# Two transformer layers with attention, ternary feed-forward and int8 projection

A Trainium2 kernel in raw Bass, and a series of changes to it. Each change is traced through the code, then its result is given.

The kernel keeps the activations of both sequence halves in `X` and runs a three-head attention, a ternary-weight feed-forward, a sixteen-head attention and an int8 product in turn. Each engine has its own instruction stream: PE multiplies and transposes into eight PSUM banks, ACT and DVE evacuate them as high and low parts, and Pool handles biases, `rstd` and further subtractions. `split_mm` forms each precise product from three matmuls over those parts. Layer 0 loops over six steps (`HALVES * H0`), and layer 1 over 32 windows whose per-engine order comes from `ORDERS` and `LAST`. Counted semaphores such as `s0_exp`, `pj0_done`, `z_free` and `o_free` order every hand-over of a buffer or bank between engines.

## The inputs

The reference program's inputs, by name, type and shape:

~~~text
L0_attn_x: float32 [2, 512, 256]
L0_attn_Wq: float32 [3, 256, 256]
L0_attn_Wk: float32 [3, 256, 256]
L0_attn_Wv: float32 [3, 256, 256]
L0_attn_fc_w: float32 [256, 256]
L0_attn_fc_b: float32 [256]
L0_ffn_W_up: float32 [1024, 256]
L0_ffn_W_gate: float32 [1024, 256]
L0_ffn_W_down: float32 [256, 1024]
L1_attn_W_Q: float32 [16, 256, 128]
L1_attn_W_K: float32 [16, 256, 128]
L1_attn_W_V: float32 [16, 256, 128]
L1_attn_W_O: float32 [16, 128, 256]
L1_attn_b_Q: float32 [16, 128]
L1_attn_b_K: float32 [16, 128]
L1_attn_b_V: float32 [16, 128]
L1_attn_b_O: float32 [256]
L1_ffn_weight: float32 [256, 256]
L1_ffn_bias: float32 [256]
~~~

## The kernel

This version passes the check below. Parts that the changes do not touch are left out, as marked.

~~~python
from contextlib import ExitStack
import concourse.bass as bass
from concourse import mybir
F32 = mybir.dt.float32
F32R = mybir.dt.float32r
BF16 = mybir.dt.bfloat16
ALU = mybir.AluOpType
ACT = mybir.ActivationFunctionType
AX = mybir.AxisListType
RADD = bass.bass_isa.ReduceOp.add
P = 128
D = 256
KD = D // P
HALVES = 2
SEQ = 512
CT = SEQ // P
TILES = HALVES * CT
EPS = 1e-5
H0 = 3
WARM = 8
DE = 1024
ECH = DE // P
FFN_STEPS = HALVES * ECH
H1 = 16
DH = 128
PAIRS = H1 // 2
WINDOWS = 2 * H1
QSCALE = float(1.0 / (DH ** 0.5))
MASKED = 1e30
HIGHEST = 3.0e38
W_COLS = KD * 2 * DH
PACK = 4 * W_COLS + 6
QMAX = 127.0
QMIN = -128.0
ROUND = 1.5 * 2.0 ** 23
def build(nc, x, wq0, wk0, wv0, fcT, fcb, wupT, wgateT, wdownT, pack1, bo1, qw, qb, out):
    ctx = ExitStack()
    with ctx:
        def sb(name, shape, dt=F32, where=ctx):
            return where.enter_context(nc.sbuf_tensor(name, shape, dt))
        def sem(name):
            return ctx.enter_context(nc.semaphore(name))
        X = sb("X", [P, TILES, D])
        XN = sb("XN", [P, CT, D])
# ... lines 45 to 108 left out
        XQT = sb("XQT", [P, TILES, KD, P], BF16)
        OUT = sb("OUT", [P, TILES, D])
# ... lines 111 to 116 left out
        SM = sb("SM", [P, 2, SEQ])
        PR = sb("PR", [P, CT, SEQ])
# ... lines 119 to 129 left out
        SIL = sb("SIL", [P, 3, SEQ], F32, memf)
        HID = sb("HID", [P, 3, SEQ], F32, memf)
# ... lines 132 to 138 left out
        bank = [ctx.enter_context(nc.psum_tensor(f"bank{i}", [P, 512], F32)) for i in range(8)]
# ... lines 140 to 175 left out
        block = ctx.enter_context(nc.Block())
        def steps(text):
            return [(step[0], int(step[1])) for step in text.split()]
        EVEN_PE = steps("T0 T1 S0 O0 T2 T3 S1 Q0 S2 O1 K1 A0 S3 V2")
        EVEN_ACT = steps("T0 T1 W2 S0 T2 T3 S1 Q0 S2 K1 A0 S3")
        EVEN_DVE = steps("T0 T1 S0 W2 O0 T2 T3 S1 Q0 S2 O1 R0 K1 S3 A0 R1")
        ODD_PE = steps("T0 T1 S0 Q0 T2 T3 S1 S2 K1 A0 S3 V2")
        ODD_ACT = steps("T0 T1 W2 S0 Q0 T2 T3 S1 S2 K1 A0 S3")
        ODD_DVE = steps("T0 T1 S0 W2 Q0 T2 T3 S1 S2 R0 K1 S3 A0 R1")
        ORDERS = {"pe": (EVEN_PE, ODD_PE), "act": (EVEN_ACT, ODD_ACT), "dve": (EVEN_DVE, ODD_DVE)}
        LAST = {"pe": {WINDOWS - 2: steps("T0 T1 S0 S1 O0 S2 T2 T3 S3 O1"),
                       WINDOWS - 1: steps("T0 T1 B0 T2 A0 T3 O0 A1 O1 I0 I1")},
                "act": {WINDOWS - 2: steps("T0 T1 S0 S1 T2 S2 T3 W2 S3"),
                        WINDOWS - 1: steps("T0 T1 B0 T2 A0 T3 A1 X0 I0 I1")},
                "dve": {WINDOWS - 4: steps("T0 T1 S0 W2 O0 T2 T3 S1 L0 Q0 S2 O1 L1 R0 K1 S3 A0 R1 L2"),
                        WINDOWS - 3: steps("T0 T1 S0 W2 N0 Q0 T2 T3 S1 N1 S2 R0 K1 N2 S3 A0 R1 N3"),
                        WINDOWS - 2: steps("T0 T1 S0 S1 X0 S2 T2 R0 T3 W2 S3 O0 R1 X1 X2 O1"),
                        WINDOWS - 1: steps("T0 T1 B0 T2 A0 T3 X3 O0")}}
        HALF_OF = [b for _ in range(PAIRS - 2) for b in range(HALVES)] + [0, 0, 1, 1]
        PAIR_OF = [p for p in range(PAIRS - 2) for _ in range(HALVES)] + [PAIRS - 2, PAIRS - 1] * 2
        FIRST_GROUP = [PAIR_OF.index(p) for p in range(PAIRS)]
        def place(w):
            return PAIR_OF[w // 2], HALF_OF[w // 2], w % 2
        def loads_v(w):
            return w % 2 == 0 and w // 2 + 1 in FIRST_GROUP[1:]
        def loads_k(w):
            return w % 2 == 1 and (w + 3) // 2 in FIRST_GROUP[1:]
        def window_work(engine, w):
            for kind, c in LAST[engine].get(w, ORDERS[engine][w % 2]):
                if w == 0 and kind == "O":
                    continue
                yield kind, c
        LN_BANKS = {0: (0, 1), 1: (6, 7), 2: (0, 1), 3: (0, 1), 4: (0, 1), 5: (6, 7)}
        GF_USES = 2 * H0
        def y_use(s, j):
            return GF_USES + (j if s == 0 else 2 + 6 * (s - 1) + CT + j)
        def v_use(s, m):
            return GF_USES + 2 + 6 * s + m
        def pj0_bank(use):
            return bank[3 + use % 3]
        QUANTISED = ((0, CT), (CT, CT + 2), (CT + 2, TILES))
        Y_BANKS = (1, 0, 1, 0, 2, 1, 3, 0)
        def q_bank(t, n=1):
            k = (0, 1, 6, 4)[t // 2]
            return bank[k][:].bitcast(BF16)[:, t % 2 * D:(t % 2 + n) * D]
        GROUPS = ((0, CT), (CT, CT + 2), (CT + 2, TILES))
        def out_bank(g, r):
            last_groups = {WINDOWS // 2 - 2: 0, WINDOWS // 2 - 1: 5}
            return bank[last_groups.get(g, 7) if r == 1 else 7]
        def split_mm(pe, dst, a_hi, a_lo, b_hi, b_lo, first, last, share=False):
            pe.matmul(dst, a_hi, b_hi, start=first, stop=False, skip_group_check=share)
            pe.matmul(dst, a_hi, b_lo, start=False, stop=False, skip_group_check=share)
            return pe.matmul(dst, a_lo, b_hi, start=False, stop=last, skip_group_check=share)
        def half_cols(b, c=0, n=CT):
            return slice(b * SEQ + c * P, b * SEQ + (c + n) * P)
        @block.sync
        def _(sp):
# ... lines 233 to 239 left out
            sp.dma_start(X[:, CT:TILES, :], x[1].rearrange("(c p) d -> p c d", p=P)).then_inc(ld_x[1], 16)
            for dst, row in ((fcb_bc, fcb), (bo_bc, bo1), (qb_bc, qb)):
                sp.dma_start(dst[:], row.rearrange("(a d) -> a d", a=1).to_broadcast([P, D])).then_inc(ld_bias, 16)
            sp.dma_start(qw_sb[:], qw.rearrange("(k p) d -> p k d", p=P)).then_inc(ld_qw, 16)
# ... lines 244 to 254 left out
            for ready, count, t0, t1 in stores:
                sp.wait_ge(ready, count)
                rows = slice(t0 % CT * P, (t0 % CT + t1 - t0) * P)
                sp.dma_start(out[t0 // CT, rows, :].rearrange("(c p) d -> p c d", p=P),
                             OUT[:, t0:t1, :]).then_inc(st_out, 16)
            sp.wait_ge(st_out, 16 * len(stores))
        @block.tensor
        def _(pe):
            def layernorm_turn(k):
                b = k % 2
                b0, b1 = LN_BANKS[k]
                for c in range(CT):
                    pe.wait_ge(ln_norm, CT * k + c + 1)
                    for j, bk in enumerate((b0, b1)):
                        mm = pe.transpose(bank[bk][:, c * P:(c + 1) * P], XN[:, c, j * P:(j + 1) * P], ident[:])
                mm.then_inc(xt_psum, 1)
# ... lines 271 to 294 left out
            def int8_weights():
                pe.wait_ge(qw_diag, 1)
                for j in range(KD):
                    mm = pe.matmul(bank[6][:, j * P:(j + 1) * P], ones[:], diag[:, j, :], start=True, stop=True)
                mm.then_inc(qw_psum, 1)
                pe.wait_ge(qw_diag, 2)
                turned = bank[7][:].bitcast(BF16)
                for o in range(KD):
                    for d in range(KD):
                        mm = pe.transpose(turned[:, d * D + o * P:d * D + (o + 1) * P],
                                          wq_b[:, o, d * P:(d + 1) * P], ident_b[:])
                mm.then_inc(qw_psum, 1)
            def project_y(s):
                b, h = divmod(s, H0)
                pe.wait_ge(xt_lo, 2 * (b + 1))
                for j in range(KD):
                    use = y_use(s, j)
# ... lines 312 to 316 left out
                    mm.then_inc(pj0_psum, 1)
            def scores0(s, m):
                b, h = divmod(s, H0)
                i = CT * s + m
                if i >= 3:
                    pe.wait_ge(s0_exp, i - 2)
                for k in range(KD):
                    mm = split_mm(pe, bank[i % 3][:], XT_hi[:, k, half_cols(b, m, 1)], XT_lo[:, k, half_cols(b, m, 1)],
                                  Y_hi[:, k, :], Y_lo[:, k, :], k == 0, k == KD - 1)
                mm.then_inc(s0_psum, 1)
            def values0(s, m):
                b, h = divmod(s, H0)
                use = v_use(s, m)
                pe.wait_ge(pj0_done, use - 2)
                for k in range(KD):
                    mm = split_mm(pe, pj0_bank(use)[:, 0:D], XT_hi[:, k, half_cols(b, m, 1)],
                                  XT_lo[:, k, half_cols(b, m, 1)], GF_hi[:, H0 + h, k, :], GF_lo[:, H0 + h, k, :],
                                  k == 0, k == KD - 1)
                mm.then_inc(pj0_psum, 1)
            def attend0(s):
                b, h = divmod(s, H0)
                if s == 0:
                    pe.wait_ge(xt_lo, 4)
                elif h == 0:
                    pe.wait_ge(qw_done, 2)
                for m in range(CT):
                    pe.wait_ge(e0_lo, CT * s + m + 1)
                    pe.wait_ge(pj0_done, v_use(s, m) + 1)
                    for c in range(CT):
                        mm = split_mm(pe, bank[6 + c // 2][:, (c % 2) * D:(c % 2 + 1) * D],
                                      E0_hi[:, m, c * P:(c + 1) * P], E0_lo[:, m, c * P:(c + 1) * P],
                                      V0_hi[:, m, :], V0_lo[:, m, :],
                                      h == 0 and m == 0 and c % 2 == 0, h == H0 - 1 and m == CT - 1, share=True)
                if h == H0 - 1:
                    mm.then_inc(o0_psum, 1)
            steps0 = HALVES * H0
            project_y(0)
            for s in range(steps0):
                if s == 0:
                    values0(0, 0)
                pe.wait_ge(pj0_done, y_use(s, KD - 1) + 1)
                for m in range(CT):
                    scores0(s, m)
                    if m >= 2 and (s, m) != (0, 2):
                        values0(s, m - 2)
                for m in range(2, CT):
                    values0(s, m)
                if s == 0:
                    layernorm_turn(1)
                if s == H0:
                    pe.wait_ge(x_added, CT)
                    int8_weights()
                if s + 1 < steps0:
                    project_y(s + 1)
                else:
                    pe.wait_ge(s0_exp, CT * steps0)
                    layernorm_turn(2)
                attend0(s)
            def up_gate(q):
                b, e = divmod(q, ECH)
                if e == 0:
                    pe.wait_ge(xt_lo, 4 + 2 * (b + 1))
                for sem_free, weights, first_bank, signal in (
                        (silu_done, T_up, 2, up_psum), (prod_done, T_gate, 4, gate_psum)):
# ... lines 381 to 474 left out
            def project_out(g, r):
# ... lines 476 to 480 left out
                elif g == WINDOWS // 2 - 1:
                    pe.wait_ge(z_free, WINDOWS + 2)
                pe.wait_ge(o_free, 2 * g + r + (out_bank(g, r) is bank[7]))
                for i in range(2):
                    cols = slice((2 * r + i) * P, (2 * r + i + 1) * P)
# ... lines 486 to 488 left out
                mm.then_inc(o_psum, 1)
            def int8_turn(t0, t1):
                for t in range(t0, t1):
                    pe.wait_ge(q_ready, t + 1)
                    for k in range(KD):
                        mm = pe.transpose(q_bank(t)[:, k * P:(k + 1) * P], XQ_b[:, t, k * P:(k + 1) * P], ident_b[:])
                    mm.then_inc(qt_psum, 1)
            def int8_product(t0, t1):
                for t in range(t0, t1):
                    pe.wait_ge(qt_done, CT if t < CT else t + 1)
                    if t >= 2:
                        pe.wait_ge(y_scaled, min(t - 1, CT))
# ... lines 501 to 504 left out
            def window(w):
                p = PAIR_OF[w // 2]
                for kind, c in window_work("pe", w):
                    if kind == "T":
                        turn(w, c)
                    elif kind == "S":
                        scores(w + 1, c)
                    elif kind == "A" and w < WINDOWS - 1:
                        attend(w)
                    elif kind == "A":
                        attend_half(c)
                    elif kind == "B":
                        attend(w - 1)
                    elif kind == "V":
                        pe.wait_ge(wa_pool, 2 * PAIR_OF[w // 2 + 1] + 2)
                        project_v(w + 2)
                    elif kind == "O":
                        project_out(w // 2 - (w < WINDOWS - 1), c)
                    elif kind in "QK":
                        q = PAIR_OF[w // 2 + 1]
                        pe.wait_ge(wa_dve, 2 * q + 1 + c)
                        if kind == "K":
                            pe.wait_ge(wa_pool, 2 * q + 1)
                        elif w == 0:
                            pe.wait_ge(z_free, 1)
                            pe.wait_ge(o_free, 1)
                        project_qk(w + 2, c)
                    elif kind == "I" and c == 0:
                        int8_turn(0, CT)
                    elif kind == "I":
                        int8_product(0, CT)
            pe.wait_ge(wa_dve, 2)
            pe.wait_ge(wa_pool, 2)
            pe.wait_ge(xt_lo, 10)
            for which in range(2):
                project_qk(0, which)
# ... lines 541 to 557 left out
        def _(act):
# ... lines 559 to 561 left out
            act.dma_start(fcT_sb[:], fcT.rearrange("(k p) o -> p k o", p=P)).then_inc(ld_fc, 16)
            def layernorm_hi(k):
                b = k % 2
                act.wait_ge(xt_psum, k + 1)
                for j, bk in enumerate(LN_BANKS[k]):
                    act.copy(XT_hi[:, j, half_cols(b)], bank[bk][:]).then_inc(xt_hi, 1)
            for g in range(GF_USES):
                act.wait_ge(pj0_psum, g + 1)
                act.mul(GF_hi[:, g, :, :].rearrange("p k e -> p (k e)"), pj0_bank(g)[:],
                        1.0 / D ** 0.5 if g < H0 else 1.0 / H0).then_inc(pj0_hi, 1)
                if g == H0 + 1:
                    layernorm_hi(0)
            def y_hi(s):
                for j in range(KD):
                    use = y_use(s, j)
                    act.wait_ge(pj0_psum, use + 1)
                    act.copy(Y_hi[:, j, :], pj0_bank(use)[:]).then_inc(pj0_hi, 1)
            y_hi(0)
            for s in range(HALVES * H0):
                def exp0(m):
                    i = CT * s + m
                    act.wait_ge(s0_max, i + 1)
                    if s > 0:
                        act.wait_ge(e0_lo, CT * (s - 1) + m + 1)
                    act.activation(E0[:, m, :], bank[i % 3][:], ACT.Exp, bias=nmax0[:, m:m + 1], scale=1.0,
                                   accum_out=sum0[:, m:m + 1]).then_inc(s0_exp, 1)
                def v_hi(m):
                    use = v_use(s, m)
                    act.wait_ge(pj0_psum, use + 1)
                    act.wait_ge(r0, CT * s + m + 1)
                    act.activation(V0_hi[:, m, :], pj0_bank(use)[:, 0:D], ACT.Copy,
                                   scale=rec0[:, m:m + 1]).then_inc(pj0_hi, 1)
                for m in range(CT):
                    if m == CT - 1:
                        v_hi(0)
                        v_hi(1)
                    exp0(m)
                for m in range(2, CT):
                    v_hi(m)
                if s == 0:
                    layernorm_hi(1)
                if s + 1 < HALVES * H0:
                    y_hi(s + 1)
            def silu(q):
                act.wait_ge(up_psum, q + 1)
                if q >= 3:
                    act.wait_ge(prod_done, q - 2)
                act.activation(SIL[:, q % 3, :], bank[2 + q % 2][:], ACT.Silu, scale=tscale[:, 0:1]).then_inc(silu_done, 1)
            def hidden_hi(q):
                act.wait_ge(prod_done, q + 1)
                if q >= 3:
                    act.wait_ge(down_done, q - 2)
                act.copy(HID_hi[:, q % 3, :], HID[:, q % 3, :]).then_inc(hid_hi, 1)
            act.wait_ge(consts, 1)
            act.activation(table[:], neg_half[:, 0:1], ACT.Silu).then_inc(table_set, 1)
            layernorm_hi(2)
            act.wait_ge(t_step, 2)
            for q in range(FFN_STEPS):
# ... lines 620 to 666 left out
            def int8_turned(g):
                for t in range(*QUANTISED[g], 2):
                    act.wait_ge(qt_psum, t + 2)
                    act.copy(XQT[:, t:t + 2, :, :].rearrange("p t k n -> p (t k n)"), q_bank(t, 2)).then_inc(qt_done, 2)
            act.wait_ge(wa_dve, 2)
            for which in range(3):
# ... lines 673 to 685 left out
            def window(w):
                p = PAIR_OF[w // 2]
                for kind, c in window_work("act", w):
                    if kind == "T":
                        probs_hi(w, c)
                    elif kind == "S":
                        exp1(w + 1, c)
                    elif kind == "A" and w < WINDOWS - 1:
                        act.wait_ge(bv_ready, p + 1)
                        z_high(w)
                    elif kind == "A":
                        z_high_half(c)
                    elif kind == "B":
                        z_high(w - 1)
                    elif kind in "QK":
                        act.wait_ge(wa_dve, 2 * PAIR_OF[w // 2 + 1] + 1 + c)
                        project_hi(w + 2, c)
                    elif kind == "W":
                        if w == 0:
                            layernorm_hi(5)
                        project_hi(w + 1, c)
                    elif kind == "X":
                        quantised(0)
                    elif kind == "I" and c == 0:
                        int8_turned(0)
                    elif kind == "I":
                        scale_tokens()
# ... lines 713 to 718 left out
        def _(pool):
# ... lines 720 to 730 left out
            def rstd(k, c0=0, c1=CT):
                pool.wait_ge(ln_var, k + 1 + (c0 > 0))
                pool.tensor_tensor(ln_rs[:, c0:c1], ln_ve[:, c0:c1], neg_half[:, c0:c1], ALU.pow).then_inc(ln_rstd, 1)
            def add_bias(k, bias, c0=0, c1=CT):
                b = k % 2
                pool.wait_ge(ln_norm, CT * k + c1)
                for c in range(c0, c1):
                    t = CT * b + c
                    pool.tensor_tensor(X[:, t, :], X[:, t, :], bias[:], ALU.add).then_inc(x_biased, 1)
            rstd(0)
            pool.wait_ge(ld_bias, 48)
            rstd(1)
            add_bias(0, fcb_bc)
            add_bias(1, fcb_bc)
            for s in range(HALVES * H0):
                for m in range(CT):
                    pool.wait_ge(e0_hi, CT * s + m + 1)
                    pool.tensor_tensor(E0_lo[:, m, :], E0[:, m, :], E0_hi[:, m, :], ALU.subtract).then_inc(e0_lo, 1)
                    if s == H0 + 1 and m == 1:
                        rstd(2)
                if s == 1:
                    pool.wait_ge(t_abs, 3)
                    nc.gpsimd.partition_all_reduce(w_sum[:], w_abs[:], P, RADD).then_inc(t_sum, 1)
            def split_a(p, i):
                pool.wait_ge(wa_hi, 3 * p + i + 1)
                pool.tensor_tensor(W_lo[p % 2][:, i, :, :].rearrange("p k e -> p (k e)"),
                                   stage[:, i * W_COLS:(i + 1) * W_COLS],
                                   W_hi[p % 2][:, i, :, :].rearrange("p k e -> p (k e)"), ALU.subtract).then_inc(wa_pool, 1)
            def split_b(p):
                pool.wait_ge(wb_dve, p + 1)
                pool.tensor_tensor(WO_lo[p % 2][:].rearrange("p h o -> p (h o)"), stage[:, 3 * W_COLS:4 * W_COLS],
                                   WO_hi[p % 2][:].rearrange("p h o -> p (h o)"), ALU.subtract).then_inc(wb_pool, 1)
# ... lines 763 to 767 left out
            for q in range(FFN_STEPS):
# ... lines 769 to 779 left out
                if q >= FFN_STEPS - CT:
                    add_bias(4, bo_bc, q - FFN_STEPS + CT, q - FFN_STEPS + CT + 1)
            def normalise(w, part):
                pool.wait_ge(s_rec, 2 * w + part + 1)
                if part == 0:
                    pool.tensor_tensor(PR[:, 0, 0:P], PR[:, 0, 0:P], rec1[:, 0:1].to_broadcast([P, P]),
                                       ALU.mult).then_inc(p_norm, 1)
                    for c in range(1, CT - 1):
                        pool.tensor_scalar(PR[:, c, 0:(c + 1) * P], PR[:, c, 0:(c + 1) * P], rec1[:, c:c + 1], 1.0,
                                           ALU.mult, ALU.mult).then_inc(p_norm, 1)
                else:
                    pool.tensor_tensor(PR[:, CT - 1, 0:P], PR[:, CT - 1, 0:P],
                                       rec1[:, CT - 1:CT].to_broadcast([P, P]), ALU.mult)
                    pool.tensor_scalar(PR[:, CT - 1, P:SEQ], PR[:, CT - 1, P:SEQ], rec1[:, CT - 1:CT], 1.0,
                                       ALU.mult, ALU.mult).then_inc(p_norm, 1)
            def window(w):
                if loads_v(w):
                    split_a(PAIR_OF[(w + 2) // 2], 2)
                    split_b(PAIR_OF[(w + 2) // 2])
                normalise(w + 1, 0)
                normalise(w + 1, 1)
                if w == WINDOWS - 4:
                    rstd(6)
                if loads_k(w):
                    split_a(PAIR_OF[(w + 3) // 2], 1)
            rstd(5)
            normalise(0, 0)
            normalise(0, 1)
            add_bias(5, bo_bc)
            split_b(0)
            for w in range(WINDOWS - 1):
                window(w)
            add_bias(6, qb_bc)
            rstd(7, 0, 2)
            rstd(7, 2, CT)
            for t in range(CT):
                pool.wait_ge(y_scaled, t + 1)
                pool.tensor_tensor(OUT[:, t, :], OUT[:, t, :], ws_bc[:], ALU.mult).then_inc(y_weighted, 1)
            add_bias(7, qb_bc, 0, 2)
            add_bias(7, qb_bc, 2, CT)
        @block.vector
        def _(dve):
            def ln_statistics(k, c0=0, c1=CT):
                b = k % 2
                for c in range(c0, c1):
                    dve.bn_stats(ln_st[:, c, :], X[:, CT * b + c, :]).then_inc(ln_stats, 1)
            def ln_variance(k, c0=0, c1=CT):
                dve.wait_ge(ln_stats, CT * k + c1)
                for c in range(c0, c1):
                    dve.bn_aggr(ln_mv[:, c, :], ln_st[:, c, :]).then_inc(ln_aggr, 1)
                dve.wait_ge(ln_aggr, CT * k + c1)
                dve.tensor_scalar(ln_ve[:, c0:c1], ln_mv[:, c0:c1, 1], EPS, None, ALU.add).then_inc(ln_var, 1)
            def ln_normalise(k, c0=0, c1=CT, part=0):
                b = k % 2
                dve.wait_ge(ln_rstd, k + 1 + part)
                for c in range(c0, c1):
                    dve.tensor_scalar(XN[:, c, :], X[:, CT * b + c, :], ln_mv[:, c, 0:1], ln_rs[:, c:c + 1],
                                      ALU.subtract, ALU.mult).then_inc(ln_norm, 1)
            def layernorm_lo(k, signals=(xt_lo, xt_lo)):
                b = k % 2
                for j, bk in enumerate(LN_BANKS[k]):
                    dve.wait_ge(xt_hi, 2 * k + j + 1)
                    dve.tensor_tensor(XT_lo[:, j, half_cols(b)], bank[bk][:], XT_hi[:, j, half_cols(b)],
                                      ALU.subtract).then_inc(signals[j], 1)
            def int8_weights(step):
                if step == 0:
                    dve.wait_ge(ld_qw, 16)
                    dve.tensor_reduce(qam[:], qw_sb[:], AX.X, ALU.max, apply_absolute_value=True).then_inc(qw_step, 1)
                elif step == 1:
                    dve.wait_ge(qw_step, 1)
                    dve.tensor_scalar(qws[:], qam[:], 1e-8, 1.0 / QMAX, ALU.max, ALU.mult).then_inc(qw_step, 1)
                    dve.wait_ge(qw_step, 2)
                    dve.reciprocal(qinv[:], qws[:]).then_inc(qw_step, 1)
                    for k in range(KD):
                        last = dve.tensor_scalar(diag[:, k, :], ident[:], qws[:, k:k + 1], None, ALU.mult)
                    last.then_inc(qw_diag, 1)
                elif step == 2:
                    dve.wait_ge(qw_step, 3)
                    for k in range(KD):
                        dve.tensor_scalar(qw_sb[:, k, :], qw_sb[:, k, :], qinv[:, k:k + 1], QMAX, ALU.mult,
                                          ALU.min).then_inc(qw_step, 1)
                elif step == 3:
                    dve.wait_ge(qw_step, 5)
                    dve.tensor_scalar(qw_sb[:], qw_sb[:], QMIN, ROUND, ALU.max, ALU.add).then_inc(qw_step, 1)
                    dve.wait_ge(qw_step, 6)
                    dve.tensor_scalar(wq_b[:], qw_sb[:], ROUND, None, ALU.subtract).then_inc(qw_diag, 1)
                else:
                    dve.wait_ge(qw_psum, 1)
                    dve.tensor_copy(ws_bc[:], bank[6][:, 0:D]).then_inc(qw_done, 1)
                    dve.wait_ge(qw_psum, 2)
                    dve.tensor_copy(wqT[:].rearrange("p k o -> p (k o)"),
                                    bank[7][:].bitcast(BF16)[:, 0:KD * D]).then_inc(qw_done, 1)
            dve.wait_ge(consts, 1)
            for g in range(GF_USES):
# ... lines 874 to 888 left out
                if g == H0 + 2:
                    ln_variance(1)
            acts = [GF_USES]
            def y_low(s):
                for j in range(KD):
                    use = y_use(s, j)
                    acts[0] += 1
                    dve.wait_ge(pj0_hi, acts[0])
                    dve.tensor_tensor(Y_lo[:, j, :], pj0_bank(use)[:], Y_hi[:, j, :],
                                      ALU.subtract).then_inc(pj0_done, 1)
            def max0(s, m):
                i = CT * s + m
                dve.wait_ge(s0_psum, i + 1)
                dve.tensor_reduce(nmax0[:, m:m + 1], bank[i % 3][:], AX.X, ALU.max, negate=True).then_inc(s0_max, 1)
            def after_exp0(s, m):
                i = CT * s + m
                dve.wait_ge(s0_exp, i + 1)
                dve.reciprocal(rec0[:, m:m + 1], sum0[:, m:m + 1]).then_inc(r0, 1)
                dve.tensor_copy(E0_hi[:, m, :], E0[:, m, :]).then_inc(e0_hi, 1)
            def v_low(s, m):
                use = v_use(s, m)
                acts[0] += 1
                dve.wait_ge(pj0_hi, acts[0])
                dve.scalar_tensor_tensor(V0_lo[:, m, :], pj0_bank(use)[:, 0:D], rec0[:, m:m + 1], V0_hi[:, m, :],
                                         ALU.mult, ALU.subtract).then_inc(pj0_done, 1)
# ... lines 914 to 924 left out
            def ternary(i, dst):
                dve.wait_ge(t_step, 2)
                if i > 0:
                    dve.wait_ge(t_ready, i)
                dve.tensor_scalar(tneg[:], wraw[:, i, :], tnhalf[:, i:i + 1], None, ALU.is_lt).then_inc(t_neg, 1)
                dve.wait_ge(t_neg, i + 1)
                dve.scalar_tensor_tensor(dst, wraw[:, i, :], thalf[:, i:i + 1], tneg[:], ALU.is_gt,
                                         ALU.subtract).then_inc(t_ready, 1)
# ... lines 933 to 959 left out
                    ternary(0, T_up2)
                elif s == 3:
                    ternary(1, T_gate2)
                elif s == 4:
                    ternary(2, T_down2)
            y_low(0)
            ln_normalise(1)
            for s in range(HALVES * H0):
                for m in range(CT):
                    max0(s, m)
                    if m == CT - 1:
                        v_low(s, 0)
                    if m >= 1:
                        after_exp0(s, m - 1)
                    if m == CT - 1:
                        v_low(s, 1)
                    if s == H0 + 1 and m == 0:
                        ln_statistics(2)
                    if s == H0 + 1 and m == 1:
                        ln_variance(2)
                after_exp0(s, CT - 1)
                for m in range(2, CT):
                    v_low(s, m)
                if s == 0:
                    layernorm_lo(1)
                if s == H0:
                    int8_weights(4)
                if s == H0 + 1:
                    dve.wait_ge(xt_psum, 2)
                    ln_normalise(2)
                if s + 1 < HALVES * H0:
                    y_low(s + 1)
                weights_between(s)
                if s == H0 - 1:
                    dve.wait_ge(o0_psum, 1)
                    add_half(0, 0)
            def load_a(p, part):
                raw = stage[:, part * W_COLS:(part + 1) * W_COLS]
                high = W_hi[p % 2][:, part, :, :].rearrange("p k e -> p (k e)")
                low = W_lo[p % 2][:, part, :, :].rearrange("p k e -> p (k e)")
                b0 = 4 * W_COLS + 2 * part
                if part == 0:
                    dve.wait_ge(ld_pack, 16 * p + 16)
                    dve.tensor_scalar(high, raw, -QSCALE, None, ALU.mult).then_inc(wa_hi, 1)
                    dve.tensor_scalar(bqk[p % 2][:, 0:2], stage[:, b0:b0 + 2], -QSCALE, None, ALU.mult)
                    dve.wait_ge(wa_hi, 3 * p + 1)
                    dve.scalar_tensor_tensor(low, raw, -QSCALE, high, ALU.mult, ALU.subtract).then_inc(wa_dve, 1)
                elif part == 1:
                    dve.tensor_copy(high, raw).then_inc(wa_hi, 1)
                    dve.tensor_copy(bqk[p % 2][:, 2:4], stage[:, b0:b0 + 2]).then_inc(wa_dve, 1)
                else:
                    dve.tensor_copy(high, raw).then_inc(wa_hi, 1)
            def load_bv(p):
                dve.wait_ge(ld_pack, 16 * p + 16)
                dve.tensor_copy(bv[p % 2][:], stage[:, 4 * W_COLS + 4:4 * W_COLS + 6]).then_inc(bv_ready, 1)
            def load_b(p):
                dve.tensor_copy(WO_hi[p % 2][:].rearrange("p h o -> p (h o)"),
                                stage[:, 3 * W_COLS:4 * W_COLS]).then_inc(wb_dve, 1)
# ... lines 1018 to 1073 left out
            def recip1(w, part):
                c0, c1 = ((0, CT - 1), (CT - 1, CT))[part]
                dve.wait_ge(s_exp, 4 * w + c1)
                dve.reciprocal(rec1[:, c0:c1], sum1[:, c0:c1]).then_inc(s_rec, 1)
# ... lines 1078 to 1082 left out
            def z_low(w):
                p, b, h = place(w)
                dve.wait_ge(z_hi, w + 1)
                dve.scalar_tensor_tensor(Z_lo[:, h, :], bank[6][:], bv[p % 2][:, h:h + 1], Z_hi[:, h, :], ALU.add,
                                         ALU.subtract).then_inc(z_free, 1)
            def z_low_half(r):
                p, b, h = place(WINDOWS - 1)
                cols = slice(2 * r * P, 2 * (r + 1) * P)
                dve.wait_ge(z_hi, WINDOWS + r)
                dve.scalar_tensor_tensor(Z_lo[:, h, cols], bank[2 + r][:, cols], bv[p % 2][:, h:h + 1],
                                         Z_hi[:, h, cols], ALU.add, ALU.subtract).then_inc(z_free, 1)
            def add_out(g, r):
                dve.wait_ge(o_psum, 2 * g + r + 1)
                rows = X[:, CT * HALF_OF[g] + 2 * r:CT * HALF_OF[g] + 2 * r + 2, :].rearrange("p t d -> p (t d)")
                dve.tensor_tensor(rows, out_bank(g, r)[:], rows, ALU.add).then_inc(o_free, 1)
            project_lo(0, 0)
            project_lo(0, 1)
# ... lines 1100 to 1113 left out
            recip1(0, 1)
            def token_absmax(g):
                t0, t1 = GROUPS[g]
                dve.wait_ge(ln_norm, CT * 6 + t1)
                dve.tensor_reduce(xam[:, t0:t1], XN[:, t0 % CT:t0 % CT + t1 - t0, :], AX.X, ALU.max,
                                  apply_absolute_value=True).then_inc(q_absmax, 1)
            def token_scale(g):
                t0, t1 = GROUPS[g]
                dve.wait_ge(q_absmax, g + 1)
                dve.tensor_scalar(xs[:, t0:t1], xam[:, t0:t1], 1.0 / QMAX, 1e-12, ALU.mult, ALU.max).then_inc(q_scale, 1)
            def token_inverse(g):
                t0, t1 = GROUPS[g]
                dve.wait_ge(q_scale, g + 1)
                dve.reciprocal(xinv[:, t0:t1], xs[:, t0:t1]).then_inc(q_inv, 1)
            def clip_above(g):
                dve.wait_ge(q_inv, g + 1)
                if g == 1:
                    dve.wait_ge(q_round, 1)
                for t in range(*GROUPS[g]):
                    c = t % CT
                    last = dve.tensor_scalar(XQ1[:, c, :], XN[:, c, :], xinv[:, t:t + 1], QMAX, ALU.mult, ALU.min)
                last.then_inc(q_clip, 1)
            def clip_below(g):
                t0, t1 = GROUPS[g]
                c = slice(t0 % CT, t0 % CT + t1 - t0)
                dve.wait_ge(q_clip, g + 1)
                if g == 1:
                    dve.wait_ge(q_ready, CT)
                dve.tensor_scalar(XQ2[:, c, :], XQ1[:, c, :], QMIN, ROUND, ALU.max, ALU.add).then_inc(q_round, 1)
            def dequantise(g):
                for t in range(*GROUPS[g]):
                    dve.wait_ge(y_psum, t + 1)
                    dve.scalar_tensor_tensor(OUT[:, t, :], bank[Y_BANKS[t]][:, 0:D], xs[:, t:t + 1], ws_bc[:],
                                             ALU.mult, ALU.mult).then_inc(y_product, 1)
            def finish(g):
                for t in range(*GROUPS[g]):
                    dve.wait_ge(*((y_weighted, t + 1) if t < CT else (y_product, t + 1 - CT)))
                    dve.wait_ge(x_biased, 2 * TILES + t + 1)
                    dve.tensor_tensor(OUT[:, t, :], OUT[:, t, :], X[:, t, :], ALU.add).then_inc(y_done, 1)
            b0_quantise = (token_absmax, token_scale, token_inverse, clip_above, clip_below)
            def window(w):
                for kind, c in window_work("dve", w):
                    if kind == "T":
                        probs_lo(w, c)
                    elif kind == "S":
                        max1(w + 1, c)
                        if c == 1 and w == 0:
                            load_bv(0)
                            load_b(0)
                        if c == 2 and loads_k(w):
                            load_a(PAIR_OF[(w + 3) // 2], 0)
                    elif kind == "R":
                        recip1(w + 1, c)
                    elif kind == "A" and w < WINDOWS - 1:
                        z_low(w)
                    elif kind == "A":
                        z_low_half(c)
                    elif kind == "B":
                        z_low(w - 1)
                    elif kind == "O":
                        if w == 2 and c == 0:
                            dve.wait_ge(x_biased, 2 * TILES)
                        add_out(w // 2 - (w < WINDOWS - 1), c)
                    elif kind in "QK":
                        project_lo(w + 2, c)
                    elif kind == "W":
                        if w == 0:
                            layernorm_lo(5, (z_free, o_free))
                        project_lo(w + 1, c)
                        if loads_v(w):
                            load_a(PAIR_OF[w // 2 + 1], 2)
                    elif kind == "L" and c < 2:
                        dve.wait_ge(o_free, WINDOWS - 4 + c)
                        ln_statistics(6, 2 * c, 2 * c + 2)
                    elif kind == "L":
                        ln_variance(6)
                    elif kind == "N":
                        ln_normalise(6, c, c + 1)
                    elif kind == "X":
                        b0_quantise[c](0)
                    if loads_v(w) and (kind, c) == (("O", 1) if w == WINDOWS - 8 else ("S", 1)):
                        load_bv(PAIR_OF[w // 2 + 1])
                        load_b(PAIR_OF[w // 2 + 1])
                if loads_k(w):
                    load_a(PAIR_OF[(w + 3) // 2], 1)
            for w in range(WINDOWS):
                window(w)
            last_group = WINDOWS // 2 - 1
            dve.wait_ge(o_free, WINDOWS)
            ln_statistics(7, 0, 2)
            ln_variance(7, 0, 2)
            z_low_half(1)
            clip_below(0)
            ln_normalise(7, 0, 2)
            token_absmax(1)
            add_out(last_group, 1)
            token_scale(1)
            dve.wait_ge(o_free, WINDOWS + 1)
            ln_statistics(7, 2, CT)
            token_inverse(1)
            ln_variance(7, 2, CT)
            clip_above(1)
            ln_normalise(7, 2, CT, 1)
            clip_below(1)
            token_absmax(2)
            token_scale(2)
            token_inverse(2)
            clip_above(2)
            clip_below(2)
            finish(0)
            for g in (1, 2):
                dequantise(g)
                finish(g)
def kernel(**inputs):
    import numpy as np
    import concourse.bacc as bacc
    from concourse.bass_utils import run_bass_kernel_spmd
    def arr(name):
        return np.ascontiguousarray(inputs[name])
    def by_pair(w):
        w = w.reshape(PAIRS, 2, KD, P, DH).transpose(0, 3, 2, 1, 4)
        return w.reshape(PAIRS, P, W_COLS)
    wo = arr("L1_attn_W_O").reshape(PAIRS, 2, DH, D).transpose(0, 2, 1, 3).reshape(PAIRS, P, W_COLS)
    biases = [arr(f"L1_attn_b_{n}").reshape(PAIRS, 2, DH).transpose(0, 2, 1) for n in "QKV"]
    pack = np.concatenate([by_pair(arr(f"L1_attn_W_{n}")) for n in "QKV"] + [wo] + biases, axis=2)
    arrays = {
        "x": arr("L0_attn_x"),
        "wq0": arr("L0_attn_Wq"), "wk0": arr("L0_attn_Wk"), "wv0": arr("L0_attn_Wv"),
        "fcT": np.ascontiguousarray(arr("L0_attn_fc_w").T), "fcb": arr("L0_attn_fc_b"),
        "wupT": np.ascontiguousarray(arr("L0_ffn_W_up").T),
        "wgateT": np.ascontiguousarray(arr("L0_ffn_W_gate").T),
        "wdownT": np.ascontiguousarray(arr("L0_ffn_W_down").T),
        "pack1": np.ascontiguousarray(pack), "bo1": arr("L1_attn_b_O"),
        "qw": arr("L1_ffn_weight"), "qb": arr("L1_ffn_bias"),
    }
    nc = bacc.Bacc("TRN2", target_bir_lowering=False, num_devices=1)
    aps = [nc.dram_tensor(n, a.shape, mybir.dt.from_np(a.dtype), kind="ExternalInput").ap() for n, a in arrays.items()]
    out = nc.dram_tensor("out", (HALVES, SEQ, D), F32, kind="ExternalOutput").ap()
    build(nc, *aps, out)
    return run_bass_kernel_spmd(nc, [arrays], core_ids=[0]).results[0]["out"]
~~~

## The check

Each version is built for the chip and then run in the instruction-level simulator with its race detector on. The run must end, and the outputs must be finite and agree with the reference within bounds. A version can fail by a data race (a PSUM bank conflict among them), a semaphore race, a deadlock, NaN or inf, wrong values, a read of memory that it has not written, or a refusal by the build. The simulator fills memory that was never written with NaN and refuses most reads of bytes that still belong to an earlier tile.

## Change 1, to the kernel above

~~~diff
--- before.py
+++ after.py
@@ -184,13 +184,13 @@
         ODD_DVE = steps("T0 T1 S0 W2 Q0 T2 T3 S1 S2 R0 K1 S3 A0 R1")
         ORDERS = {"pe": (EVEN_PE, ODD_PE), "act": (EVEN_ACT, ODD_ACT), "dve": (EVEN_DVE, ODD_DVE)}
         LAST = {"pe": {WINDOWS - 2: steps("T0 T1 S0 S1 O0 S2 T2 T3 S3 O1"),
-                       WINDOWS - 1: steps("T0 T1 B0 T2 A0 T3 O0 A1 O1 I0 I1")},
+                       WINDOWS - 1: steps("T0 T1 B0 T2 A0 T3 I0 O0 A1 I1 O1")},
                 "act": {WINDOWS - 2: steps("T0 T1 S0 S1 T2 S2 T3 W2 S3"),
-                        WINDOWS - 1: steps("T0 T1 B0 T2 A0 T3 A1 X0 I0 I1")},
+                        WINDOWS - 1: steps("T0 T1 B0 T2 A0 T3 X0 I0 A1 I1")},
                 "dve": {WINDOWS - 4: steps("T0 T1 S0 W2 O0 T2 T3 S1 L0 Q0 S2 O1 L1 R0 K1 S3 A0 R1 L2"),
                         WINDOWS - 3: steps("T0 T1 S0 W2 N0 Q0 T2 T3 S1 N1 S2 R0 K1 N2 S3 A0 R1 N3"),
-                        WINDOWS - 2: steps("T0 T1 S0 S1 X0 S2 T2 R0 T3 W2 S3 O0 R1 X1 X2 O1"),
-                        WINDOWS - 1: steps("T0 T1 B0 T2 A0 T3 X3 O0")}}
+                        WINDOWS - 2: steps("T0 T1 S0 S1 O0 S2 T2 R0 T3 S3 W2 O1 R1 X0 X1 X2"),
+                        WINDOWS - 1: steps("T0 T1 X3 B0 T2 X4 A0 T3 O0 A1 O1")}}
         HALF_OF = [b for _ in range(PAIRS - 2) for b in range(HALVES)] + [0, 0, 1, 1]
         PAIR_OF = [p for p in range(PAIRS - 2) for _ in range(HALVES)] + [PAIRS - 2, PAIRS - 1] * 2
         FIRST_GROUP = [PAIR_OF.index(p) for p in range(PAIRS)]
@@ -216,12 +216,12 @@
         QUANTISED = ((0, CT), (CT, CT + 2), (CT + 2, TILES))
         Y_BANKS = (1, 0, 1, 0, 2, 1, 3, 0)
         def q_bank(t, n=1):
-            k = (0, 1, 6, 4)[t // 2]
-            return bank[k][:].bitcast(BF16)[:, t % 2 * D:(t % 2 + n) * D]
+            k = 0 if t < CT else 6 if t < CT + 2 else 4
+            t0 = t if t < CT else t % 2
+            return bank[k][:].bitcast(BF16)[:, t0 * D:(t0 + n) * D]
         GROUPS = ((0, CT), (CT, CT + 2), (CT + 2, TILES))
         def out_bank(g, r):
-            last_groups = {WINDOWS // 2 - 2: 0, WINDOWS // 2 - 1: 5}
-            return bank[last_groups.get(g, 7) if r == 1 else 7]
+            return bank[5 if g == WINDOWS // 2 - 1 and r == 1 else 7]
         def split_mm(pe, dst, a_hi, a_lo, b_hi, b_lo, first, last, share=False):
             pe.matmul(dst, a_hi, b_hi, start=first, stop=False, skip_group_check=share)
             pe.matmul(dst, a_hi, b_lo, start=False, stop=False, skip_group_check=share)
@@ -795,9 +795,10 @@
             def window(w):
                 if loads_v(w):
                     split_a(PAIR_OF[(w + 2) // 2], 2)
-                    split_b(PAIR_OF[(w + 2) // 2])
                 normalise(w + 1, 0)
                 normalise(w + 1, 1)
+                if loads_v(w):
+                    split_b(PAIR_OF[(w + 2) // 2])
                 if w == WINDOWS - 4:
                     rstd(6)
                 if loads_k(w):
@@ -1160,7 +1161,7 @@
                         if c == 1 and w == 0:
                             load_bv(0)
                             load_b(0)
-                        if c == 2 and loads_k(w):
+                        if c == 1 and loads_k(w):
                             load_a(PAIR_OF[(w + 3) // 2], 0)
                     elif kind == "R":
                         recip1(w + 1, c)
@@ -1191,38 +1192,34 @@
                         ln_normalise(6, c, c + 1)
                     elif kind == "X":
                         b0_quantise[c](0)
-                    if loads_v(w) and (kind, c) == (("O", 1) if w == WINDOWS - 8 else ("S", 1)):
+                    if loads_v(w) and (kind, c) == ("O", 1):
                         load_bv(PAIR_OF[w // 2 + 1])
                         load_b(PAIR_OF[w // 2 + 1])
                 if loads_k(w):
                     load_a(PAIR_OF[(w + 3) // 2], 1)
             for w in range(WINDOWS):
                 window(w)
-            last_group = WINDOWS // 2 - 1
             dve.wait_ge(o_free, WINDOWS)
             ln_statistics(7, 0, 2)
             ln_variance(7, 0, 2)
-            z_low_half(1)
-            clip_below(0)
+            dve.wait_ge(o_free, WINDOWS + 1)
+            ln_statistics(7, 2, CT)
+            ln_variance(7, 2, CT)
             ln_normalise(7, 0, 2)
             token_absmax(1)
-            add_out(last_group, 1)
+            ln_normalise(7, 2, CT, 1)
             token_scale(1)
-            dve.wait_ge(o_free, WINDOWS + 1)
-            ln_statistics(7, 2, CT)
+            token_absmax(2)
             token_inverse(1)
-            ln_variance(7, 2, CT)
+            token_scale(2)
             clip_above(1)
-            ln_normalise(7, 2, CT, 1)
+            token_inverse(2)
             clip_below(1)
-            token_absmax(2)
-            token_scale(2)
-            token_inverse(2)
             clip_above(2)
             clip_below(2)
-            finish(0)
-            for g in (1, 2):
-                dequantise(g)
+            for g in range(len(GROUPS)):
+                if g > 0:
+                    dequantise(g)
                 finish(g)
 def kernel(**inputs):
     import numpy as np
~~~

The change reorders the last windows on three engines, moves several weight loads and splits, drops bank 0 from `out_bank`, and packs the turned tiles 0 to 3 into bank 0 through `q_bank`. Two things are to be checked: whether PE transposes and ACT copies in bank 0 are ordered between `int8_turn` and `int8_turned`, and whether the reordered `LAST` steps leave no circular wait.

With the new `q_bank`, `k` is 0 for `t` 0 to 3 and `t0` equals `t`. Tiles 0 and 1 take bf16 columns 0 to 511 of bank 0, tiles 2 and 3 columns 512 to 1023. ACT's `int8_turned(0)` waits `qt_psum` 2, copies the first pair out of bank 0 and signals only `qt_done`. PE meanwhile goes on to tile 2, where `int8_turn` waits `pe.wait_ge(q_ready, t + 1)`, count 3. That wait concerns the input `XQ_b`, and ACT runs `X0` ahead of `I0`. In the printed lines PE first waits on `qt_done` in `int8_product`, step `I1`.

Nothing therefore orders PE's transposes of tile 2 after ACT's copy of tiles 0 and 1. The columns differ, but the Trainium skill's PSUM page says two engines in one bank and quadrant collide whichever bytes they touch.

In `LAST`, DVE's `X3` and `X4` wait on `q_inv` and `q_clip`, which earlier DVE steps raise. PE and ACT both place `I0` ahead of `A1`, so those orders agree. The fault is a data race on bank 0.

Verdict: it fails with a data race.

Result: the version failed with a data race.

~~~text
PsumBankConflict: PSUM bank conflict (core 0): PE WRITE(bank0) and the earlier Activation READ(bank0) both use PSUM bank 0, partitions 0-31, and nothing orders them: the earlier instruction is Activation instruction #503 and engine PE is only synchronized with Activation instructions through #502. Two engines may not access one 2048-byte PSUM bank within the same 32-partition quadrant at the same time, reads included and whether or not their bytes overlap (here partitions 0-127 on Activation and 0-127 on PE): the bank is one single-ported RAM per partition and the hardware does not arbitrate. On trn2 the NEFF runs to completion and NRT reports TRAINIUM_NC_ERROR_TYPE_PSUM_COLLISION (NRT_EXEC_COMPLETED_WITH_ERR, code 1004), a colliding read can return corrupted data and a colliding Activation or DVE write is mostly dropped; measured for every pairing of a PE write, an Activation read or write and a DVE read or write in one block, clean across quadrants and across banks. Order the two with a semaphore wait, or put them on different banks. (neuron-cc's scheduler fences such pairs, in a pass concourse does not run; Tile serializes the accesses to each PSUM bank.)
[cut]
~~~

## Change 2, to the kernel above

~~~diff
--- before.py
+++ after.py
@@ -205,7 +205,7 @@
                 if w == 0 and kind == "O":
                     continue
                 yield kind, c
-        LN_BANKS = {0: (0, 1), 1: (6, 7), 2: (0, 1), 3: (0, 1), 4: (0, 1), 5: (6, 7)}
+        LN_BANKS = {0: (0, 1), 1: (0, 1), 2: (0, 1), 3: (0, 1), 4: (0, 1), 5: (6, 7)}
         GF_USES = 2 * H0
         def y_use(s, j):
             return GF_USES + (j if s == 0 else 2 + 6 * (s - 1) + CT + j)
@@ -320,6 +320,8 @@
                 i = CT * s + m
                 if i >= 3:
                     pe.wait_ge(s0_exp, i - 2)
+                if i == 2 * CT:
+                    pe.wait_ge(xt_lo, 4)
                 for k in range(KD):
                     mm = split_mm(pe, bank[i % 3][:], XT_hi[:, k, half_cols(b, m, 1)], XT_lo[:, k, half_cols(b, m, 1)],
                                   Y_hi[:, k, :], Y_lo[:, k, :], k == 0, k == KD - 1)
@@ -335,9 +337,7 @@
                 mm.then_inc(pj0_psum, 1)
             def attend0(s):
                 b, h = divmod(s, H0)
-                if s == 0:
-                    pe.wait_ge(xt_lo, 4)
-                elif h == 0:
+                if s > 0 and h == 0:
                     pe.wait_ge(qw_done, 2)
                 for m in range(CT):
                     pe.wait_ge(e0_lo, CT * s + m + 1)
@@ -354,20 +354,22 @@
             for s in range(steps0):
                 if s == 0:
                     values0(0, 0)
+                    values0(0, 1)
                 pe.wait_ge(pj0_done, y_use(s, KD - 1) + 1)
                 for m in range(CT):
                     scores0(s, m)
-                    if m >= 2 and (s, m) != (0, 2):
+                    if m >= 2 and s > 0:
                         values0(s, m - 2)
                 for m in range(2, CT):
                     values0(s, m)
-                if s == 0:
-                    layernorm_turn(1)
                 if s == H0:
                     pe.wait_ge(x_added, CT)
                     int8_weights()
                 if s + 1 < steps0:
                     project_y(s + 1)
+                    if s == 1:
+                        pe.wait_ge(s0_exp, 2 * CT)
+                        layernorm_turn(1)
                 else:
                     pe.wait_ge(s0_exp, CT * steps0)
                     layernorm_turn(2)
@@ -585,23 +587,37 @@
                         act.wait_ge(e0_lo, CT * (s - 1) + m + 1)
                     act.activation(E0[:, m, :], bank[i % 3][:], ACT.Exp, bias=nmax0[:, m:m + 1], scale=1.0,
                                    accum_out=sum0[:, m:m + 1]).then_inc(s0_exp, 1)
+                def e_hi(m):
+                    act.wait_ge(s0_exp, CT * s + m + 1)
+                    act.copy(E0_hi[:, m, :], E0[:, m, :]).then_inc(e0_hi, 1)
                 def v_hi(m):
                     use = v_use(s, m)
                     act.wait_ge(pj0_psum, use + 1)
                     act.wait_ge(r0, CT * s + m + 1)
                     act.activation(V0_hi[:, m, :], pj0_bank(use)[:, 0:D], ACT.Copy,
                                    scale=rec0[:, m:m + 1]).then_inc(pj0_hi, 1)
-                for m in range(CT):
-                    if m == CT - 1:
-                        v_hi(0)
-                        v_hi(1)
-                    exp0(m)
-                for m in range(2, CT):
-                    v_hi(m)
+                exp0(0)
                 if s == 0:
-                    layernorm_hi(1)
+                    v_hi(0)
+                e_hi(0)
+                exp0(1)
+                e_hi(1)
+                if s == 0:
+                    v_hi(1)
+                exp0(2)
+                if s > 0:
+                    v_hi(0)
+                e_hi(2)
+                if s > 0:
+                    v_hi(1)
+                exp0(3)
+                v_hi(2)
+                v_hi(3)
+                e_hi(3)
                 if s + 1 < HALVES * H0:
                     y_hi(s + 1)
+                if s == 1:
+                    layernorm_hi(1)
             def silu(q):
                 act.wait_ge(up_psum, q + 1)
                 if q >= 3:
@@ -741,7 +757,6 @@
             pool.wait_ge(ld_bias, 48)
             rstd(1)
             add_bias(0, fcb_bc)
-            add_bias(1, fcb_bc)
             for s in range(HALVES * H0):
                 for m in range(CT):
                     pool.wait_ge(e0_hi, CT * s + m + 1)
@@ -749,6 +764,7 @@
                     if s == H0 + 1 and m == 1:
                         rstd(2)
                 if s == 1:
+                    add_bias(1, fcb_bc)
                     pool.wait_ge(t_abs, 3)
                     nc.gpsimd.partition_all_reduce(w_sum[:], w_abs[:], P, RADD).then_inc(t_sum, 1)
             def split_a(p, i):
@@ -904,7 +920,6 @@
                 i = CT * s + m
                 dve.wait_ge(s0_exp, i + 1)
                 dve.reciprocal(rec0[:, m:m + 1], sum0[:, m:m + 1]).then_inc(r0, 1)
-                dve.tensor_copy(E0_hi[:, m, :], E0[:, m, :]).then_inc(e0_hi, 1)
             def v_low(s, m):
                 use = v_use(s, m)
                 acts[0] += 1
@@ -963,15 +978,19 @@
                 elif s == 4:
                     ternary(2, T_down2)
             y_low(0)
-            ln_normalise(1)
             for s in range(HALVES * H0):
                 for m in range(CT):
                     max0(s, m)
-                    if m == CT - 1:
+                    if s == 1 and m in (1, 2):
+                        ln_normalise(1, 2 * m - 2, 2 * m)
+                    if s == 0 and m == 0:
+                        after_exp0(0, 0)
+                    if m >= 1 and (s, m) != (0, 1):
+                        after_exp0(s, m - 1)
+                    if s == 0 and m in (1, 2):
+                        v_low(s, m - 1)
+                    if s > 0 and m == CT - 1:
                         v_low(s, 0)
-                    if m >= 1:
-                        after_exp0(s, m - 1)
-                    if m == CT - 1:
                         v_low(s, 1)
                     if s == H0 + 1 and m == 0:
                         ln_statistics(2)
@@ -980,8 +999,6 @@
                 after_exp0(s, CT - 1)
                 for m in range(2, CT):
                     v_low(s, m)
-                if s == 0:
-                    layernorm_lo(1)
                 if s == H0:
                     int8_weights(4)
                 if s == H0 + 1:
@@ -989,6 +1006,8 @@
                     ln_normalise(2)
                 if s + 1 < HALVES * H0:
                     y_low(s + 1)
+                if s == 1:
+                    layernorm_lo(1)
                 weights_between(s)
                 if s == H0 - 1:
                     dve.wait_ge(o0_psum, 1)
~~~

The change delays the second half's layernorm to step 1 and turns it through banks 0 and 1, and moves the `E0_hi` copies to ACT. Two things are to be checked: whether banks 0 and 1 hold no live scores from `layernorm_turn(1)` until `layernorm_lo(1)` has read them, and whether the new `v_hi` and `v_low` order matches the `pj0_hi` counts without a circular wait.

`scores0` writes `bank[i % 3]`. PE issues `layernorm_turn(1)` after scores 0 to 7 and `pe.wait_ge(s0_exp, 2 * CT)`. Only eight exponentials can have been issued by then, so count 8 means all have read their banks, and each waited for DVE's maximum through `s0_max`. The next scores are `i` 8 in bank 2, 9 in bank 0 and 10 in bank 1. Score 8 first waits `xt_lo` 4, raised when `layernorm_lo(1)` has read both banks, behind ACT's reads at `xt_hi` 3 and 4. Banks 0 and 1 hold no live scores meanwhile.

ACT calls `v_hi` 0 to 3 in order and DVE `v_low` in the same order, so step 0 uses `pj0_hi` 9 to 12 on both sides. `v_hi(0)` needs `values0(0, 0)`, issued before the scores, and `r0` 1, raised after `max0(0, 0)`. From step 1, `v_hi(1)` needs a product behind `scores0(s, 3)`, which waits only for that step's first exponential.

Pool's `add_bias(1, fcb_bc)` waits `ln_norm` 8, raised at `m` 2 of DVE's step 1. No circle forms.

Verdict: it passes the check.

Result: the version passed the check.

## Change 3, on top of change 2

~~~diff
--- before.py
+++ after.py
@@ -764,7 +764,6 @@
                     if s == H0 + 1 and m == 1:
                         rstd(2)
                 if s == 1:
-                    add_bias(1, fcb_bc)
                     pool.wait_ge(t_abs, 3)
                     nc.gpsimd.partition_all_reduce(w_sum[:], w_abs[:], P, RADD).then_inc(t_sum, 1)
             def split_a(p, i):
@@ -920,6 +919,7 @@
                 i = CT * s + m
                 dve.wait_ge(s0_exp, i + 1)
                 dve.reciprocal(rec0[:, m:m + 1], sum0[:, m:m + 1]).then_inc(r0, 1)
+                dve.tensor_copy(E0_hi[:, m, :], E0[:, m, :]).then_inc(e0_hi, 1)
             def v_low(s, m):
                 use = v_use(s, m)
                 acts[0] += 1
~~~

The change removes the Pool call `add_bias(1, fcb_bc)` and adds a DVE copy into `E0_hi`, with an `e0_hi` increment, to `after_exp0`. Two things are to be checked: whether every write of `E0_hi` is ordered and each `e0_hi` count stands for one finished tile, and whether `x_biased` and the second half of `X` still receive what later waits and reads require.

`after_exp0` now waits `s0_exp`, issues the reciprocal that raises `r0`, then copies `E0` into `E0_hi[:, m, :]` and raises `e0_hi`. ACT's `e_hi(m)` still writes the same tile and raises the same semaphore. In step 0, tile 0, both need `s0_exp` 1. ACT passes `v_hi(0)` first, whose `r0` wait puts it behind the DVE reciprocal, but the DVE copy is the next instruction and no ACT wait covers it. The two writes of `E0_hi` tile 0 are unordered.

The count breaks as well. Each tile raises `e0_hi` twice, so Pool's wait for 2, meant for tile 1, is met by tile 0 alone. The double write on tile 0 is met earlier.

The printed `add_bias` calls 0, 4 and 5 now give `x_biased` 12, while DVE waits `2 * TILES`, 16, at `O0` of window 2. `add_bias(6, qb_bc)` stands behind Pool's windows, which need `s_rec` from DVE steps after that wait. The second half would also lack `fcb`. Step 0 comes long before this, so the version fails by a data race.

Verdict: it fails with a data race.

Result: the version failed with a data race.

~~~text
RaceCondition: Single-core race (core 0)
WRITE(E0_hi) without proper synchronization with prior op WRITE(E0_hi) which is DVE instruction #35, but this WRITE is only synchronized with DVE instructions through #34.
Prior Instruction I-6122 : DVE TensorCopy out=[dt.float32r@E0_hi_set:[[2048, 128], [1, 512]]] in=[dt.float32@E0_set:[[2048, 128], [1, 512]]]  update:S[e0_hi]++1
Current Instruction I-4426 : ACT TensorCopy wait:S[s0_exp]>=1 out=[dt.float32r@E0_hi_set:[[2048, 128], [1, 512]]] in=[dt.float32@E0_set:[[2048, 128], [1, 512]]]  update:S[e0_hi]++1
~~~

## Change 4, to the kernel above

This one passes the check and is taken as given; a later change starts from it.

~~~diff
--- before.py
+++ after.py
@@ -184,13 +184,13 @@
         ODD_DVE = steps("T0 T1 S0 W2 Q0 T2 T3 S1 S2 R0 K1 S3 A0 R1")
         ORDERS = {"pe": (EVEN_PE, ODD_PE), "act": (EVEN_ACT, ODD_ACT), "dve": (EVEN_DVE, ODD_DVE)}
         LAST = {"pe": {WINDOWS - 2: steps("T0 T1 S0 S1 O0 S2 T2 T3 S3 O1"),
-                       WINDOWS - 1: steps("T0 T1 B0 T2 A0 T3 O0 A1 O1 I0 I1")},
+                       WINDOWS - 1: steps("T0 T1 B0 T2 A0 T3 I0 O0 A1 I1 O1")},
                 "act": {WINDOWS - 2: steps("T0 T1 S0 S1 T2 S2 T3 W2 S3"),
-                        WINDOWS - 1: steps("T0 T1 B0 T2 A0 T3 A1 X0 I0 I1")},
+                        WINDOWS - 1: steps("T0 T1 B0 T2 A0 T3 X0 I0 A1 I1")},
                 "dve": {WINDOWS - 4: steps("T0 T1 S0 W2 O0 T2 T3 S1 L0 Q0 S2 O1 L1 R0 K1 S3 A0 R1 L2"),
                         WINDOWS - 3: steps("T0 T1 S0 W2 N0 Q0 T2 T3 S1 N1 S2 R0 K1 N2 S3 A0 R1 N3"),
-                        WINDOWS - 2: steps("T0 T1 S0 S1 X0 S2 T2 R0 T3 W2 S3 O0 R1 X1 X2 O1"),
-                        WINDOWS - 1: steps("T0 T1 B0 T2 A0 T3 X3 O0")}}
+                        WINDOWS - 2: steps("T0 T1 S0 S1 O0 S2 T2 R0 T3 S3 W2 O1 R1 X0 X1 X2"),
+                        WINDOWS - 1: steps("T0 T1 X3 B0 T2 X4 A0 T3 O0 A1 O1")}}
         HALF_OF = [b for _ in range(PAIRS - 2) for b in range(HALVES)] + [0, 0, 1, 1]
         PAIR_OF = [p for p in range(PAIRS - 2) for _ in range(HALVES)] + [PAIRS - 2, PAIRS - 1] * 2
         FIRST_GROUP = [PAIR_OF.index(p) for p in range(PAIRS)]
@@ -220,8 +220,7 @@
             return bank[k][:].bitcast(BF16)[:, t % 2 * D:(t % 2 + n) * D]
         GROUPS = ((0, CT), (CT, CT + 2), (CT + 2, TILES))
         def out_bank(g, r):
-            last_groups = {WINDOWS // 2 - 2: 0, WINDOWS // 2 - 1: 5}
-            return bank[last_groups.get(g, 7) if r == 1 else 7]
+            return bank[5 if g == WINDOWS // 2 - 1 and r == 1 else 7]
         def split_mm(pe, dst, a_hi, a_lo, b_hi, b_lo, first, last, share=False):
             pe.matmul(dst, a_hi, b_hi, start=first, stop=False, skip_group_check=share)
             pe.matmul(dst, a_hi, b_lo, start=False, stop=False, skip_group_check=share)
@@ -354,10 +353,11 @@
             for s in range(steps0):
                 if s == 0:
                     values0(0, 0)
+                    values0(0, 1)
                 pe.wait_ge(pj0_done, y_use(s, KD - 1) + 1)
                 for m in range(CT):
                     scores0(s, m)
-                    if m >= 2 and (s, m) != (0, 2):
+                    if m >= 2 and s > 0:
                         values0(s, m - 2)
                 for m in range(2, CT):
                     values0(s, m)
@@ -795,9 +795,10 @@
             def window(w):
                 if loads_v(w):
                     split_a(PAIR_OF[(w + 2) // 2], 2)
-                    split_b(PAIR_OF[(w + 2) // 2])
                 normalise(w + 1, 0)
                 normalise(w + 1, 1)
+                if loads_v(w):
+                    split_b(PAIR_OF[(w + 2) // 2])
                 if w == WINDOWS - 4:
                     rstd(6)
                 if loads_k(w):
@@ -1160,7 +1161,7 @@
                         if c == 1 and w == 0:
                             load_bv(0)
                             load_b(0)
-                        if c == 2 and loads_k(w):
+                        if c == 1 and loads_k(w):
                             load_a(PAIR_OF[(w + 3) // 2], 0)
                     elif kind == "R":
                         recip1(w + 1, c)
@@ -1191,38 +1192,34 @@
                         ln_normalise(6, c, c + 1)
                     elif kind == "X":
                         b0_quantise[c](0)
-                    if loads_v(w) and (kind, c) == (("O", 1) if w == WINDOWS - 8 else ("S", 1)):
+                    if loads_v(w) and (kind, c) == ("O", 1):
                         load_bv(PAIR_OF[w // 2 + 1])
                         load_b(PAIR_OF[w // 2 + 1])
                 if loads_k(w):
                     load_a(PAIR_OF[(w + 3) // 2], 1)
             for w in range(WINDOWS):
                 window(w)
-            last_group = WINDOWS // 2 - 1
             dve.wait_ge(o_free, WINDOWS)
             ln_statistics(7, 0, 2)
             ln_variance(7, 0, 2)
-            z_low_half(1)
-            clip_below(0)
+            dve.wait_ge(o_free, WINDOWS + 1)
+            ln_statistics(7, 2, CT)
+            ln_variance(7, 2, CT)
             ln_normalise(7, 0, 2)
             token_absmax(1)
-            add_out(last_group, 1)
+            ln_normalise(7, 2, CT, 1)
             token_scale(1)
-            dve.wait_ge(o_free, WINDOWS + 1)
-            ln_statistics(7, 2, CT)
+            token_absmax(2)
             token_inverse(1)
-            ln_variance(7, 2, CT)
+            token_scale(2)
             clip_above(1)
-            ln_normalise(7, 2, CT, 1)
+            token_inverse(2)
             clip_below(1)
-            token_absmax(2)
-            token_scale(2)
-            token_inverse(2)
             clip_above(2)
             clip_below(2)
-            finish(0)
-            for g in (1, 2):
-                dequantise(g)
+            for g in range(len(GROUPS)):
+                if g > 0:
+                    dequantise(g)
                 finish(g)
 def kernel(**inputs):
     import numpy as np
~~~

## Change 5, to the kernel above

~~~diff
--- before.py
+++ after.py
@@ -320,6 +320,8 @@
                 i = CT * s + m
                 if i >= 3:
                     pe.wait_ge(s0_exp, i - 2)
+                if i == 2 * CT:
+                    pe.wait_ge(xt_lo, 4)
                 for k in range(KD):
                     mm = split_mm(pe, bank[i % 3][:], XT_hi[:, k, half_cols(b, m, 1)], XT_lo[:, k, half_cols(b, m, 1)],
                                   Y_hi[:, k, :], Y_lo[:, k, :], k == 0, k == KD - 1)
@@ -335,9 +337,7 @@
                 mm.then_inc(pj0_psum, 1)
             def attend0(s):
                 b, h = divmod(s, H0)
-                if s == 0:
-                    pe.wait_ge(xt_lo, 4)
-                elif h == 0:
+                if s > 0 and h == 0:
                     pe.wait_ge(qw_done, 2)
                 for m in range(CT):
                     pe.wait_ge(e0_lo, CT * s + m + 1)
~~~

The change removes the `xt_lo` wait at the start of `attend0(0)` and places the same wait in `scores0` before the first score of step 2. Two things are to be checked: whether the second half of `XT_hi` and `XT_lo` is complete before PE first reads it, and whether `layernorm_hi(1)` and `layernorm_lo(1)` have read banks 6 and 7 before `attend0(0)` writes them.

Steps 0 to 2 have `b` 0, so `scores0` and `values0` read `half_cols(0, ...)` there. The first step with `b` 1 is step 3, and `project_y(3)` waits `pe.wait_ge(xt_lo, 2 * (b + 1))`, count 4. `layernorm_lo(1)` raises counts 3 and 4 after `xt_hi` 3 and 4, and the new wait at `i` 8 stands earlier still. The second half of `XT_hi` and `XT_lo` is complete in time.

`LN_BANKS[1]` is still `(6, 7)`. PE issues `layernorm_turn(1)`, `project_y(1)`, then `attend0(0)`, whose products go to `bank[6 + c // 2]`. For `m` 0 it waits only `e0_lo` 1 and `pj0_done` 9. Count 9 comes from `v_low(0, 0)`, fed by ACT's `v_hi(0)`. ACT issues `layernorm_hi(1)` only after `v_hi(3)`, and DVE issues `layernorm_lo(1)` after `v_low(0, 3)`.

Both waits can thus pass while the turned tiles are still unread. PE overwrites bank 6 with attention products, and ACT's read of bank 6, held only by `xt_psum` 2, has no order against them. The removed wait was what held PE back. This is a data race on bank 6, and bank 7 is exposed likewise.

Verdict: it fails with a data race.

Result: the version failed with a data race.

~~~text
PsumBankConflict: PSUM bank conflict (core 0): Activation READ(bank6) and the earlier PE WRITE(bank6) both use PSUM bank 6, partitions 0-31, and nothing orders them: the earlier instruction is PE instruction #126 and engine Activation is only synchronized with PE instructions through #108. Two engines may not access one 2048-byte PSUM bank within the same 32-partition quadrant at the same time, reads included and whether or not their bytes overlap (here partitions 0-127 on PE and 0-127 on Activation): the bank is one single-ported RAM per partition and the hardware does not arbitrate. On trn2 the NEFF runs to completion and NRT reports TRAINIUM_NC_ERROR_TYPE_PSUM_COLLISION (NRT_EXEC_COMPLETED_WITH_ERR, code 1004), a colliding read can return corrupted data and a colliding Activation or DVE write is mostly dropped; measured for every pairing of a PE write, an Activation read or write and a DVE read or write in one block, clean across quadrants and across banks. Order the two with a semaphore wait, or put them on different banks. (neuron-cc's scheduler fences such pairs, in a pass concourse does not run; Tile serializes the accesses to each PSUM bank.)
[cut]
~~~

## Change 6, on top of change 4

~~~diff
--- before.py
+++ after.py
@@ -353,11 +353,10 @@
             for s in range(steps0):
                 if s == 0:
                     values0(0, 0)
-                    values0(0, 1)
                 pe.wait_ge(pj0_done, y_use(s, KD - 1) + 1)
                 for m in range(CT):
                     scores0(s, m)
-                    if m >= 2 and s > 0:
+                    if m >= 2 and (s, m) != (0, 2):
                         values0(s, m - 2)
                 for m in range(2, CT):
                     values0(s, m)
~~~

The change removes the early `values0(0, 1)` and issues it inside the score loop of step 0, after `scores0(0, 3)`. Two things are to be checked: whether each `values0` of step 0 is issued exactly once and in the order that `v_use` and `pj0_psum` count, and whether `scores0(0, 3)` can complete without needing a value product that PE issues after it.

In step 0 PE issues `values0(0, 0)` before the scores. In the score loop `(s, m) != (0, 2)` bars `m` 2, `m` 3 issues `values0(0, 1)`, and the closing loop issues products 2 and 3. `v_use(0, m)` is 8 + `m`, so the uses run 8, 9, 10, 11. `pj0_psum`, at 8 after six products for `GF_hi` and two for `Y_hi`, climbs to 9 through 12, the counts `v_hi` waits for. Use 9 takes bank 3, last held by use 6, and needs `pj0_done` 7; PE has already passed `pj0_done` 8. Later steps keep products 0 and 1 at `m` 2 and 3.

`scores0(0, 3)` has `i` 3 and waits `s0_exp` 1, from `exp0(0)`, ACT's first instruction of the step. That needs `max0(0, 0)`, which needs the first scores. ACT's `v_hi(1)` stands behind `exp0(2)` and `v_hi(0)`, and DVE's `v_low(0, 1)` behind `max0(0, 3)`. Nothing the fourth score needs waits for use 9. `values0(0, 3)` then waits `pj0_done` 9, fed by use 8, so no circle closes.

Verdict: it passes the check.

Result: the version passed the check.
